# A change to a kernel

A Trainium2 kernel in Tile for eight cores. Each change is traced through the code before it is run; then its result is given, and at the end why.

## The inputs

From the reference program:

~~~python
kernel_name = 'mk_hybrid_d1_jaxref_r8_34913c'
~~~

The reference program's inputs, by name, type and shape, before any split over the cores:

~~~text
L0_attn_a_x: bfloat16 [16, 256, 128]
L0_attn_a_rms_w: bfloat16 [128]
L0_attn_a_in_W: bfloat16 [128, 512]
L0_attn_a_in_b: bfloat16 [512]
L0_attn_a_conv_w: bfloat16 [256, 4]
L0_attn_a_conv_b: bfloat16 [256]
L0_attn_a_A_log: bfloat16 [256, 16]
L0_attn_a_dbc_W: bfloat16 [256, 48]
L0_attn_a_dbc_b: bfloat16 [48]
L0_attn_a_dup_W: bfloat16 [16, 256]
L0_attn_a_dup_b: bfloat16 [256]
L0_attn_a_out_W: bfloat16 [256, 128]
L0_attn_a_out_b: bfloat16 [128]
L0_attn_b_W_in: bfloat16 [512, 128]
L0_attn_b_b_in: bfloat16 [512]
L0_attn_b_W_out: bfloat16 [128, 128]
L0_attn_b_b_out: bfloat16 [128]
L0_ffn_gate_w: bfloat16 [16, 128]
L0_ffn_expert_bias: bfloat16 [16]
L0_ffn_w_gate: bfloat16 [16, 128, 128]
L0_ffn_w_up: bfloat16 [16, 128, 128]
L0_ffn_w_down: bfloat16 [16, 128, 128]
L0_ffn_shared_gate_w: bfloat16 [128, 128]
L0_ffn_shared_up_w: bfloat16 [128, 128]
L0_ffn_shared_down_w: bfloat16 [128, 128]
~~~

## The kernel

This version passes the check below. Lines that stand in the diff are not repeated here, as marked.

~~~python
import numpy as np
import ml_dtypes
import concourse.bass as bass
from concourse import mybir
BF = mybir.dt.bfloat16
F32 = mybir.dt.float32
HF = mybir.dt.float16
# ... lines 8 to 13 stand in the diff
    nc = tc.nc
    V, S, G, T, Q = nc.vector, nc.scalar, nc.gpsimd, nc.tensor, nc.sync
    bf = ml_dtypes.bfloat16
    NB, NT, E = 2, 256, 16
    x_in = ins["L0_attn_a_x"]
    out = outs[0]
    ident_d = nc.inline_tensor(np.eye(128, dtype=np.float32).astype(bf), name="ident_c")
    cst = tc.sbuf_pool(name="cst", bufs=1)
    wk = tc.sbuf_pool(name="wk", bufs=2)
    one = tc.sbuf_pool(name="one", bufs=1)
# ... lines 24 to 30 stand in the diff
        for b in range(NB):
            x0 = cst.tile([128, 2, 128], BF, name=f"x0_{b}")
            Q.dma_start(out=x0[:], in_=x_in[b, :, :].rearrange("(p c) d -> p c d", c=2))
            x0s.append(x0)
        ident = cst.tile([128, 128], BF, name="ident")
        S.dma_start(out=ident[:], in_=ident_d[:, :])
        inW = cst.tile([128, 512], BF, name="inW")
        S.dma_start(out=inW[:], in_=ins["L0_attn_a_in_W"][:, :])
        cwb = wk.tile([128, 256, 4], BF, name="cwb", tag="hc", bufs=4)
        S.dma_start(out=cwb[:], in_=ins["L0_attn_a_conv_w"][:, :].unsqueeze(0).to_broadcast([128, 256, 4]))
        def col(name, key, n):
            t = cst.tile([128, n], BF, name=name)
            Q.dma_start(out=t[:], in_=ins[key][:].rearrange("(n p) -> p n", p=128))
            return t
        rmsw_b = col("rmsw_b", "L0_attn_a_rms_w", 1)
        inb_b = col("inb_b", "L0_attn_a_in_b", 4)
        cvb_b = col("cvb_b", "L0_attn_a_conv_b", 2)
        cwn_b = cst.tile([128, 2, 4], BF, name="cwn_b")
        Q.dma_start(out=cwn_b[:], in_=ins["L0_attn_a_conv_w"][:, :].rearrange("(h p) k -> p h k", p=128))
        dbcW = cst.tile([128, 2, 49], BF, name="dbcW")
        V.memset(dbcW[:], 0.0)
        dsrc = ins["L0_attn_a_dbc_W"][:, :].rearrange("(h p) n -> p h n", p=128)
        S.dma_start(out=dbcW[:, :, 0:16], in_=dsrc[:, :, 0:16])
        S.dma_start(out=dbcW[:, :, 17:49], in_=dsrc[:, :, 16:48])
        dbcb = cst.tile([49, 1], BF, name="dbcb")
        V.memset(dbcb[:], 1.0)
        Q.dma_start(out=dbcb[0:16, :], in_=ins["L0_attn_a_dbc_b"][0:16].rearrange("(n o) -> n o", o=1))
        Q.dma_start(out=dbcb[17:49, :], in_=ins["L0_attn_a_dbc_b"][16:48].rearrange("(n o) -> n o", o=1))
        dupW = cst.tile([17, 256], BF, name="dupW")
        S.dma_start(out=dupW[0:16, :], in_=ins["L0_attn_a_dup_W"][:, :])
        S.dma_start(out=dupW[16:17, :], in_=ins["L0_attn_a_dup_b"][:].rearrange("(o n) -> o n", o=1))
        alog = cst.tile([128, 2, 16], BF, name="alog")
        Q.dma_start(out=alog[:], in_=ins["L0_attn_a_A_log"][:, :].rearrange("(h p) n -> p h n", p=128))
        def bcrow(name, key, n, eng=Q):
            t = cst.tile([128, n], BF, name=name)
            eng.dma_start(out=t[:], in_=ins[key][:].unsqueeze(0).to_broadcast([128, n]))
            return t
        outb = bcrow("outb", "L0_attn_a_out_b", 128, S)
        outW = cst.tile([128, 2, 128], BF, name="outW")
        mhalf = cst.tile([128, 4], F32, name="mhalf")
        G.memset(mhalf[:], -0.5)
        AT4 = []
        for i in range(8):
            t = cst.tile([128, 4, NT], F32, name=f"adec{i}")
# ... lines 75 to 81 stand in the diff
        inb = cst.tile([128, 4], F32, name="inb")
        cwn = cst.tile([128, 2, 4], F32, name="cwn")
        corr = cst.tile([128, 2, 3], F32, name="corr")
        x1b = cst.tile([128, 2], F32, name="x1b")
        dbcbf = cst.tile([49, 1], F32, name="dbcbf")
        negA = cst.tile([128, 2, 16], F32, name="negA")
        WT = {nm: cst.tile([128, 17, 128], BF, name=nm + "_T") for nm in ("w_gate", "w_up", "w_down")}
        WinT = cst.tile([128, 512], BF, name="WinT")
        WoT = cst.tile([128, 128], BF, name="WoT")
        gwT = cst.tile([128, 16], BF, name="gwT")
        eb2 = cst.tile([128, 16], F32, name="eb2")
        bin_r = cst.tile([1, 512], BF, name="bin_r")
        late = {}
        def late_loads():
            Q.dma_start(out=outW[:], in_=ins["L0_attn_a_out_W"][:, :].rearrange("(h p) n -> p h n", p=128))
            late["ebias"] = bcrow("ebias", "L0_ffn_expert_bias", 16)
            late["bout"] = bcrow("bout", "L0_attn_b_b_out", 128)
            V.tensor_scalar(out=eb2[:], in0=late["ebias"][:], scalar1=2.0, scalar2=None, op0=ALU.mult)
            Q.dma_start(out=bin_r[:], in_=ins["L0_attn_b_b_in"][:].rearrange("(o n) -> o n", o=1))
            Q.dma_start_transpose(out=gwT[:], in_=ins["L0_ffn_gate_w"][:, :])
            for nm in ("w_gate", "w_up", "w_down"):
                Q.dma_start_transpose(out=WT[nm][:, 16, :], in_=ins["L0_ffn_shared_" + nm[2:] + "_w"][:, :])
                Q.dma_start_transpose(out=WT[nm][:, 0:16, :].rearrange("d e i -> d (e i)"),
                                      in_=ins["L0_ffn_" + nm][:, :, :].rearrange("e i d -> (e i) d"))
# ... lines 106 to 124 stand in the diff
            for i, (mu, ad) in enumerate(rows):
                V.tensor_scalar(out=ve[:, :, i:i + 1], in0=mv[:, :, 1:2], scalar1=mu, scalar2=ad, op0=ALU.mult, op1=ALU.add)
            rs = wk.tile([128, 2, n], F32, name="rs" + nm)
            G.tensor_tensor(out=rs[:].rearrange("p c n -> p (c n)"), in0=ve[:].rearrange("p c n -> p (c n)"),
                            in1=mhalf[:, 0:2 * n], op=ALU.pow)
            return mv, rs
        def normed(x, mv, rs, i, nm, dt=HF):
            t = wk.tile([128, 2, 128], dt, name=nm, bufs=1 if dt == F32 else 2)
            for c in range(2):
                V.tensor_scalar(out=t[:, c, :], in0=x[:, c, :], scalar1=mv[:, c, 0:1], scalar2=rs[:, c, i:i + 1],
                                op0=ALU.subtract, op1=ALU.mult)
            return t
        def transp2(src, nm):
            ps = pw.tile([128, 2, 128], HF, name="tps" + nm, tag="w")
# ... lines 139 to 157 stand in the diff
            V.tensor_tensor(out=corr[:, :, 1:2], in0=corr[:, :, 2:3], in1=cwn[:, :, 1:2], op=ALU.add)
# ... lines 159 to 218 stand in the diff
                S.activation(out=AT4[g][:, n, 1:], in_=m["dl"][:, hf, 1:], func=AF.Exp,
                             scale=negA[:, hf, 4 * q + n:4 * q + n + 1])
        def mamba_group(m, g):
            hf, q = divmod(g, 4)
            dx, BC = m["dx"], m["BC"]
            if g == 0:
                m["py"] = pa.tile([128, 2, NT], F32, name="py", tag="a")
                m["yg"] = wk.tile([128, 2, NT], HF, name="yg")
            py, yg = m["py"], m["yg"]
# ... lines 228 to 259 stand in the diff
            for c in range(2):
                T.matmul(out=pgt[:, c, :], lhsT=xT[:, 128 * c:128 * c + 128], rhs=gwT[:], start=True, stop=True)
# ... lines 262 to 275 stand in the diff
            V.reciprocal(out=sm[:], in_=sm[:])
            cb = wk.tile([128, 2, 16], HF, name="cb")
            V.scalar_tensor_tensor(out=cb[:], in0=sc[:], scalar=2.826, in1=sm[:].unsqueeze(2).to_broadcast([128, 2, 16]),
                                   op0=ALU.mult, op1=ALU.mult)
# ... lines 280 to 285 stand in the diff
            Q.dma_start(out=cd[:, :], in_=cT[:])
# ... lines 287 to 338 stand in the diff
            P4s = []
            for c in range(2):
# ... lines 341 to 350 stand in the diff
            s2 = wk.tile([128, 2, 32], F32, name="s2")
            V.reduce_sum(out=s2[:], in_=sq[:], axis=AX)
# ... lines 353 to 368 stand in the diff
            X = normed(x, mv, rs, 0, "XB", F32)
# ... lines 370 to 379 stand in the diff
                for j in range(4):
                    ph = pw.tile([128, 2, 256], F32, name="psq", tag="w")
# ... lines 382 to 393 stand in the diff
                d = ds[q // 2]
                o = 2 * (q % 2)
                S.activation(out=l[:], in_=d[:, o:o + 2], func=AF.Ln, bias=1e-4)
                S.activation(out=d[:, o:o + 2], in_=l[:], func=AF.Exp, scale=-2.0)
                for hd in range(2 * q, 2 * q + 2):
                    for qc in range(2):
                        for kc in range(2):
# ... lines 401 to 406 stand in the diff
            gr = wk.tile([128, 2, 16, 8], F32, name="gr", bufs=1)
            V.tensor_tensor(out=gr[:], in0=Gt[:], in1=rd[:].unsqueeze(3).to_broadcast([128, 2, 16, 8]), op=ALU.mult)
            O = wk.tile([128, 2, 16, 8], HF, name="O")
            V.tensor_tensor(out=O[:], in0=pav[:, :, :, 0:8], in1=gr[:], op=ALU.mult)
# ... lines 411 to 421 stand in the diff
        def gather(x, b):
            every = wk.tile([128, 8, 256], BF, name=f"every{b}", tag="dist", bufs=5)
            with tc.collective(replica_groups=[list(range(8))], shared_outs=[every[:]], sems=1) as cc:
                (recv,) = cc.sems
                cc.remote_dma_broadcast_einops(every[:], x[:].rearrange("p c d -> p (c d)"), remote_sem=recv, repeat="R p f -> S p R f")
# ... lines 427 to 471 stand in the diff
~~~

## The check

Each version is built for the chip and then run in the instruction-level simulator with its race detector on. The run must end, and the outputs must be finite and agree with the reference within bounds. A version can fail by a data race, a semaphore race, a deadlock, NaN or inf, wrong values, a read of memory that it has not written, or a refusal by the build. The simulator fills memory that was never written with NaN and refuses most reads of bytes that still belong to an earlier tile. Tile gives a tile its slot at its first write; tiles of one tag take their slots in the order in which the code first writes them, while other ready work may be reordered; a deadlock over slots is found when the kernel is built. The race detector takes semaphore waits and drains, with what follows from them, as order. Queue order serves between TensorE's matmuls and transposes, except in the row-tile case below; on another engine it does not order a compute instruction's write after an earlier compute instruction's read, whatever the distance. It also counts as data races, when nothing orders them, two engines on one PSUM bank and 32-partition quadrant, reads included; two matmuls from different row tiles of one tiling mode into one bank and quadrant; and two Pool instructions in which different Q7 cores both read or both write the same 16 partitions, the cores being counted from each operand's start partition. A wait on an engine's compute instruction covers its earlier compute instructions. Most reads of SBUF or PSUM bytes last written under another tensor's name are refused, padding included.

## Change 1, to the kernel above

~~~diff
--- before.py
+++ after.py
@@ -8,6 +8,7 @@
 ALU = mybir.AluOpType
 AF = mybir.ActivationFunctionType
 AX = mybir.AxisListType.X
+ET = mybir.EngineType
 def input_shard_spec():
     return {"L0_attn_a_x": (("core_a", "core_b", "hbm"), None, None)}
 def kernel(tc, ins, outs):
@@ -24,7 +25,7 @@
     pw = tc.psum_pool(name="pw", bufs=6)
     pa = tc.psum_pool(name="pa", bufs=2)
     with cst as cst, wk as wk, one as one, pw as pw, pa as pa, \
-            tc.manual_schedule(engines={mybir.EngineType.Activation, mybir.EngineType.SP}), \
+            tc.manual_schedule(engines={ET.Activation, ET.SP, ET.DVE, ET.Pool}), \
             nc.allow_low_precision("bf16 operands, fp32 accumulation"), \
             nc.allow_non_contiguous_dma(reason="small parameter loads"):
         x0s = []
@@ -75,7 +76,6 @@
             G.memset(t[:, :, 0:1], 0.0)
             AT4.append(t)
         ones1 = cst.tile([1, 128], BF, name="ones1")
-        G.memset(ones1[:], 1.0)
         identh = cst.tile([128, 128], HF, name="identh")
         rmsw = cst.tile([128, 1], F32, name="rmsw")
         Wc = cst.tile([128, 4, 256], HF, name="Wc")
@@ -106,19 +106,38 @@
             Q.dma_start_transpose(out=WinT[:], in_=ins["L0_attn_b_W_in"][:, :])
             Q.dma_start_transpose(out=WoT[:], in_=ins["L0_attn_b_W_out"][:, :])
         AF_ = cst.tile([128, 2, 2 * 16 * 32 + 2], BF, name="AQK")
-        G.memset(AF_[:], 0.0)
         AQ = AF_[:, 0, 2:1026].rearrange("p (c h r) -> p c h r", c=2, h=16)
         AK = AF_[:, 1, 0:1024].rearrange("p (c h r) -> p c h r", c=2, h=16)
-        G.memset(AQ[:, :, :, 10:12], 1.0)
-        G.memset(AK[:, :, :, 8:10], 0.25)
         Vgs = [cst.tile([128, 2, 16, 9], BF, name=f"Vg{b}") for b in range(NB)]
-        for b in range(NB):
-            G.memset(Vgs[b][:], 1.0)
-        def ln_stats(x, b, nm, rows):
+        def run(main, *fillers):
+            fillers = list(fillers)
+            while True:
+                try:
+                    w = next(main)
+                except StopIteration as e:
+                    return e.value
+                acc = 0.0
+                while acc < w and fillers:
+                    try:
+                        acc += next(fillers[0])
+                    except StopIteration:
+                        fillers.pop(0)
+        def seq(*fs):
+            for f in fs:
+                yield from f
+        def late_memsets():
+            G.memset(ones1[:], 1.0)
+            G.memset(AF_[:], 0.0)
+            G.memset(AQ[:, :, :, 10:12], 1.0)
+            G.memset(AK[:, :, :, 8:10], 0.25)
+            for b in range(NB):
+                G.memset(Vgs[b][:], 1.0)
+        def ln_stats(x, nm, rows):
             st = wk.tile([128, 2, 6], F32, name="st" + nm)
             mv = wk.tile([128, 2, 2], F32, name="mv" + nm)
             for c in range(2):
                 V.bn_stats(out=st[:, c, :], in_=x[:, c, :])
+            for c in range(2):
                 V.bn_aggr(out=mv[:, c, :], in_=st[:, c, :])
             n = len(rows)
             ve = wk.tile([128, 2, n], F32, name="ve" + nm)
@@ -139,19 +158,21 @@
             for c in range(2):
                 T.transpose(out=ps[:, c, :], in_=src[:, c, :], identity=identh[:])
             return ps
-        def pre_a(b):
+        def pre_stats(b):
             x0 = x0s[b]
             e1, e2 = 1e-5, 1e-6
-            mv, rs = ln_stats(x0, b, "A", [(1.0, e1), (1.0 + e2, e1 * e2)])
-            h = normed(x0, mv, rs, 1, "hA")
-            ps = transp2(h, "A")
+            mv, rs = ln_stats(x0, "A", [(1.0, e1), (1.0 + e2, e1 * e2)])
             hT = wk.tile([128, 3 + NT], HF, name="hT")
             V.memset(hT[:, 0:3], 0.0)
-            V.tensor_scalar(out=hT[:, 3:].rearrange("m (p c) -> m c p", c=2), in0=ps[:], scalar1=rmsw[:], scalar2=None, op0=ALU.mult)
             return dict(b=b, x0=x0, mv=mv, rs=rs, hT=hT)
+        def pre_h(m):
+            h = normed(m["x0"], m["mv"], m["rs"], 1, "hA")
+            m["tp"] = transp2(h, "A")
+        def pre_hT(m):
+            V.tensor_scalar(out=m["hT"][:, 3:].rearrange("m (p c) -> m c p", c=2), in0=m["tp"][:], scalar1=rmsw[:], scalar2=None, op0=ALU.mult)
+        def wc(k):
+            V.tensor_tensor(out=Wc[:, k, :], in0=inW[:, 0:256], in1=cwb[:, :, k], op=ALU.mult)
         def consts():
-            for k in range(4):
-                V.tensor_tensor(out=Wc[:, k, :], in0=inW[:, 0:256], in1=cwb[:, :, k], op=ALU.mult)
             V.tensor_copy(out=inb[:], in_=inb_b[:])
             V.tensor_tensor(out=cwn[:], in0=cwn_b[:], in1=inb[:, 0:2].unsqueeze(2).to_broadcast([128, 2, 4]), op=ALU.mult)
             V.tensor_copy(out=corr[:, :, 2:3], in_=cwn[:, :, 0:1])
@@ -159,60 +180,68 @@
             V.tensor_tensor(out=corr[:, :, 0:1], in0=corr[:, :, 1:2], in1=cwn[:, :, 2:3], op=ALU.add)
             V.tensor_tensor(out=x1b[:].unsqueeze(2), in0=corr[:, :, 0:1], in1=cwn[:, :, 3:4], op=ALU.add)
             V.tensor_tensor(out=x1b[:], in0=x1b[:], in1=cvb_b[:], op=ALU.add)
-        def pre_b(m):
-            b, x0, mv, rs, hT = m["b"], m["x0"], m["mv"], m["rs"], m["hT"]
+            V.tensor_copy(out=dbcbf[:], in_=dbcb[:])
+        def pre_px(m):
+            hT = m["hT"]
             px = pw.tile([128, 2, NT], F32, name="px", tag="w")
             for hf in range(2):
                 for k in range(4):
                     T.matmul(out=px[:, hf, :], lhsT=Wc[:, k, 128 * hf:128 * hf + 128], rhs=hT[:, k:k + NT], start=(k == 0), stop=(k == 3))
+            m["px"] = px
+        def pre_x1(m):
+            px = m["px"]
             V.tensor_tensor(out=px[:, :, 0:3], in0=px[:, :, 0:3], in1=corr[:], op=ALU.subtract)
-            x1 = wk.tile([128, 2, NT], HF, name="x1T")
+            x1 = m["x1"] = wk.tile([128, 2, NT], HF, name="x1T")
             for hf in range(2):
                 S.activation(out=x1[:, hf, :], in_=px[:, hf, :], func=AF.Silu, bias=x1b[:, hf:hf + 1])
+        def pre_dbc(m):
+            b, x1 = m["b"], m["x1"]
             pd = pw.tile([49, NT], F32, name="pd", tag="w")
             for hf in range(2):
                 T.matmul(out=pd[:], lhsT=dbcW[:, hf, :], rhs=x1[:, hf, :], start=(hf == 0), stop=(hf == 1))
             dbc = wk.tile([49, NT], HF, name="dbcT")
-            if b == 0:
-                V.tensor_copy(out=dbcbf[:], in_=dbcb[:])
             V.tensor_scalar(out=dbc[:], in0=pd[:], scalar1=dbcbf[:], scalar2=None, op0=ALU.add)
             bcd = nc.dram_tensor(f"bcd{b}", [32, NT], HF)
             Q.dma_start(out=bcd[:, :], in_=dbc[17:49, :])
-            BC = []
+            m["BC"] = BC = []
             for i in range(2):
                 t = wk.tile([128, 16, NT], HF, name=f"bc{i}", tag="bc", bufs=4)
                 for z in range(0, 16, 4):
                     Q.dma_start(out=t[:, z:z + 4, :], in_=bcd[16 * i + z:16 * i + z + 4, :].unsqueeze(0).to_broadcast([128, 4, NT]))
                 BC.append(t)
+            pu = m["pu"] = pw.tile([128, 2, NT], F32, name="pu", tag="w")
+            for hf in range(2):
+                T.matmul(out=pu[:, hf, :], lhsT=dupW[:, 128 * hf:128 * hf + 128], rhs=dbc[0:17, :], start=True, stop=True)
+        def pre_g(m):
             pg = pw.tile([128, 2, NT], F32, name="pg", tag="w")
             for hf in range(2):
-                T.matmul(out=pg[:, hf, :], lhsT=inW[:, 256 + 128 * hf:384 + 128 * hf], rhs=hT[:, 3:], start=True, stop=True)
-            sg = wk.tile([128, 2, NT], HF, name="sgT")
+                T.matmul(out=pg[:, hf, :], lhsT=inW[:, 256 + 128 * hf:384 + 128 * hf], rhs=m["hT"][:, 3:], start=True, stop=True)
+            sg = m["sg"] = wk.tile([128, 2, NT], HF, name="sgT")
             for hf in range(2):
                 S.activation(out=sg[:, hf, :], in_=pg[:, hf, :], func=AF.Silu, bias=inb[:, 2 + hf:3 + hf])
-            base = wk.tile([128, 2, 128], F32, name="baseA")
-            xn = normed(x0, mv, rs, 0, "xnA", F32)
-            G.tensor_tensor(out=base[:], in0=xn[:], in1=x0[:], op=ALU.add)
+        def pre_base(m):
+            base = m["base"] = wk.tile([128, 2, 128], F32, name="baseA")
+            xn = normed(m["x0"], m["mv"], m["rs"], 0, "xnA", F32)
+            G.tensor_tensor(out=base[:], in0=xn[:], in1=m["x0"][:], op=ALU.add)
             G.tensor_tensor(out=base[:], in0=base[:], in1=outb[:].unsqueeze(1).to_broadcast([128, 2, 128]), op=ALU.add)
-            m.update(base=base, x1=x1, sg=sg, dbc=dbc, BC=BC)
-        def mamba_sp(m):
-            dbc, x1 = m["dbc"], m["x1"]
-            pu = pw.tile([128, 2, NT], F32, name="pu", tag="w")
-            for hf in range(2):
-                T.matmul(out=pu[:, hf, :], lhsT=dupW[:, 128 * hf:128 * hf + 128], rhs=dbc[0:17, :], start=True, stop=True)
-            ab = wk.tile([128, 2, NT], F32, name="ab", tag="sq", bufs=1)
-            for hf in range(2):
-                S.activation(out=ab[:, hf], in_=pu[:, hf], func=AF.Abs)
+        def sp_abs(m):
+            m["ab"] = ab = wk.tile([128, 2, NT], F32, name="ab", tag="sq", bufs=1)
+            for hf in range(2):
+                S.activation(out=ab[:, hf], in_=m["pu"][:, hf], func=AF.Abs)
+        def sp_log(m):
+            ab = m["ab"]
             for hf in range(2):
                 S.activation(out=ab[:, hf], in_=ab[:, hf], func=AF.Exp, scale=-1.0)
             for hf in range(2):
                 S.activation(out=ab[:, hf], in_=ab[:, hf], func=AF.Ln, bias=1.0)
-            dl = pw.tile([128, 2, NT], F32, name="dl", tag="w")
-            dx = wk.tile([128, 2, NT], HF, name="dx")
+        def sp_dl(m):
+            pu, ab = m["pu"], m["ab"]
+            m["dl"] = dl = pw.tile([128, 2, NT], F32, name="dl", tag="w")
+            m["dx"] = dx = wk.tile([128, 2, NT], HF, name="dx")
             for hf in range(2):
                 V.scalar_tensor_tensor(out=dl[:, hf], in0=pu[:, hf], scalar=0.0, in1=ab[:, hf], op0=ALU.max, op1=ALU.add)
-                V.tensor_tensor(out=dx[:, hf], in0=dl[:, hf], in1=x1[:, hf], op=ALU.mult)
-            m["dl"], m["dx"] = dl, dx
+            for hf in range(2):
+                V.tensor_tensor(out=dx[:, hf], in0=dl[:, hf], in1=m["x1"][:, hf], op=ALU.mult)
         def mamba_exps(m, g):
             hf, q = divmod(g, 4)
             for n in range(4):
@@ -228,32 +257,43 @@
             bx = wk.tile([128, 4, NT], HF, name="bx", bufs=4)
             V.tensor_tensor(out=bx[:], in0=BC[0][:, 4 * q:4 * q + 4, :],
                             in1=dx[:, hf, :].unsqueeze(1).to_broadcast([128, 4, NT]), op=ALU.mult)
+            yield 0.6
+            if g == 5:
+                V.tensor_tensor(out=yg[:, 0, :], in0=py[:, 0, :], in1=m["sg"][:, 0, :], op=ALU.mult)
             V.tensor_tensor_scan(out=bx[:].rearrange("p n t -> p (n t)"),
                                  data0=AT4[g][:].rearrange("p n t -> p (n t)"),
                                  data1=bx[:].rearrange("p n t -> p (n t)"),
                                  initial=0.0, op0=ALU.mult, op1=ALU.add)
             hc = wk.tile([128, 4, NT], HF, name="hc", bufs=4)
-            eng = V if g in (3, 7) else G
+            eng = V if g == 7 else G
             eng.tensor_tensor(out=hc[:], in0=bx[:], in1=BC[1][:, 4 * q:4 * q + 4, :], op=ALU.mult)
             for n in range(4):
                 T.matmul(out=py[:, hf, :], lhsT=identh[:], rhs=hc[:, n, :],
                          start=(q + n == 0), stop=(q == 3 and n == 3))
-            if q == 3:
-                V.tensor_tensor(out=yg[:, hf, :], in0=py[:, hf, :], in1=m["sg"][:, hf, :], op=ALU.mult)
+            yield 2.2
+        def mamba_scan(m):
+            for g in range(8):
+                yield from mamba_group(m, g)
         def mamba_out(m):
             yg = m["yg"]
+            yield 1.0
+            V.tensor_tensor(out=yg[:, 1, :], in0=m["py"][:, 1, :], in1=m["sg"][:, 1, :], op=ALU.mult)
             po = pw.tile([128, 2, 128], F32, name="po", tag="w")
             for c in range(2):
                 for hf in range(2):
                     T.matmul(out=po[:, c, :], lhsT=yg[:, hf, :].rearrange("d (p c) -> d c p", c=2)[:, c, :], rhs=outW[:, hf, :],
                              start=(hf == 0), stop=(hf == 1))
+            yield 0.8
             x1o = wk.tile([128, 2, 128], F32, name="xres")
             V.tensor_tensor(out=x1o[:], in0=po[:], in1=m["base"][:], op=ALU.add)
             return x1o
-        def ffn_r(x, b, li, last):
-            mv, rs = ln_stats(x, b, "F", [(1.0, 1e-5)])
+        groups = [[16]] + [list(range(i, i + 2)) for i in range(0, 16, 2)]
+        def ffn(x, b, li, last):
+            mv, rs = ln_stats(x, "F", [(1.0, 1e-5)])
+            yield 0.8
             xn = normed(x, mv, rs, 0, "xnF")
             ps = transp2(xn, "F")
+            yield 0.6
             xT = wk.tile([128, 256], HF, name="xTF")
             V.tensor_copy(out=xT[:], in_=ps[:].rearrange("d c p -> d (c p)"))
             pgt = pw.tile([128, 2, 16], F32, name="pgt", tag="w")
@@ -262,14 +302,25 @@
             sc = wk.tile([128, 2, 16], F32, name="sc")
             S.preload_act_table_set("silu_and_others")
             S.activation(out=sc[:], in_=pgt[:], func=AF.Tanh, scale=0.5)
+            sg = wk.tile([128, 17, 256], HF, name="sgF")
+            def gate(g):
+                n = len(g)
+                ph = pw.tile([128, 2, 256], F32, name="ph", tag="w")
+                for i, e in enumerate(g):
+                    T.matmul(out=ph[:, i, :], lhsT=WT["w_gate"][:, e, :], rhs=xT[:], start=True, stop=True)
+                S.activation(out=sg[:, g[0]:g[0] + n, :], in_=ph[:, 0:n, :], func=AF.Silu)
+            for g in groups[:4]:
+                gate(g)
+            yield 0.8
             sel = wk.tile([128, 2, 16], F32, name="sel")
             V.tensor_tensor(out=sel[:], in0=sc[:], in1=eb2[:].unsqueeze(1).to_broadcast([128, 2, 16]), op=ALU.add)
             m8 = wk.tile([128, 2, 8], F32, name="m8")
             rep = wk.tile([128, 2, 16], F32, name="rep")
+            V.tensor_scalar(out=sc[:], in0=sc[:], scalar1=1.0, scalar2=1e-9, op0=ALU.add, op1=ALU.max)
             for c in range(2):
                 V.max(out=m8[:, c, :], in_=sel[:, c, :])
+            for c in range(2):
                 V.match_replace(out=rep[:, c, :], in_to_replace=m8[:, c, :], in_values=sel[:, c, :], imm_value=-3e38)
-            V.tensor_scalar(out=sc[:], in0=sc[:], scalar1=1.0, scalar2=1e-9, op0=ALU.add, op1=ALU.max)
             V.scalar_tensor_tensor(out=sc[:], in0=rep[:], scalar=-1e38, in1=sc[:], op0=ALU.is_lt, op1=ALU.mult)
             sm = wk.tile([128, 2], F32, name="sm")
             V.reduce_sum(out=sm[:], in_=sc[:], axis=AX)
@@ -280,6 +331,7 @@
             pc = pw.tile([16, 256], HF, name="pc", tag="w")
             for c in range(2):
                 T.transpose(out=pc[:, 128 * c:128 * c + 128], in_=cb[:, c, :], identity=identh[:])
+            yield 0.5
             cT = wk.tile([16, 256], HF, name="cT")
             V.tensor_copy(out=cT[:], in_=pc[:])
             cd = nc.dram_tensor(f"cd{b}_{li}", [16, 256], HF)
@@ -287,52 +339,52 @@
             cB = wk.tile([128, 16, 256], HF, name="cB", tag="bc", bufs=4)
             for z in range(0, 16, 4):
                 Q.dma_start(out=cB[:, z:z + 4, :], in_=cd[z:z + 4, :].unsqueeze(0).to_broadcast([128, 4, 256]))
-            return dict(x=x, xT=xT, cB=cB, last=last)
-        groups = [[16]] + [list(range(i, i + 2)) for i in range(0, 16, 2)]
-        def ffn_g(f):
-            xT = f["xT"]
-            sg = wk.tile([128, 17, 256], HF, name="sgF")
-            for g in groups:
-                n = len(g)
-                ph = pw.tile([128, 2, 256], F32, name="ph", tag="w")
-                for i, e in enumerate(g):
-                    T.matmul(out=ph[:, i, :], lhsT=WT["w_gate"][:, e, :], rhs=xT[:], start=True, stop=True)
-                S.activation(out=sg[:, g[0]:g[0] + n, :], in_=ph[:, 0:n, :], func=AF.Silu)
-            f["sg"] = sg
-        def ffn_d(f):
-            x, xT, cB, last, sg = f["x"], f["xT"], f["cB"], f["last"], f["sg"]
+            for g in groups[4:]:
+                gate(g)
             py = pa.tile([128, 2, 128], F32, name="pyF", tag="a")
-            first = True
-            tt = None
-            for gi, g in enumerate(groups):
+            first = [True]
+            def up(g, dst):
                 n = len(g)
                 pu = pw.tile([128, 2, 256], F32, name="puF", tag="w")
                 for i, e in enumerate(g):
                     T.matmul(out=pu[:, i, :], lhsT=WT["w_up"][:, e, :], rhs=xT[:], start=True, stop=True)
-                if g[0] % 4 == 0:
-                    tt = wk.tile([128, 4, 256], HF, name="ttF", bufs=4)
-                o = g[0] % 4
-                V.tensor_tensor(out=tt[:, o:o + n, :], in0=pu[:, 0:n, :], in1=sg[:, g[0]:g[0] + n, :], op=ALU.mult)
-                done = []
-                if g[0] == 16:
-                    done = [16]
-                elif o == 2:
-                    done = list(range(g[0] - 2, g[0] + 2))
-                    V.tensor_tensor(out=tt[:], in0=tt[:], in1=cB[:, g[0] - 2:g[0] + 2, :], op=ALU.mult)
-                for e in done:
-                    for c in range(2):
-                        T.matmul(out=py[:, c, :], lhsT=tt[:, e % 4, 128 * c:128 * c + 128], rhs=WT["w_down"][:, e, :],
-                                 start=first, stop=(e == 15), skip_group_check=True)
-                        first = False
+                V.tensor_tensor(out=dst[:, 0:n, :], in0=pu[:, 0:n, :], in1=sg[:, g[0]:g[0] + n, :], op=ALU.mult)
+            def down(e, src):
+                for c in range(2):
+                    T.matmul(out=py[:, c, :], lhsT=src[:, 128 * c:128 * c + 128], rhs=WT["w_down"][:, e, :],
+                             start=first[0], stop=(e == 15), skip_group_check=True)
+                    first[0] = False
+            tts = wk.tile([128, 1, 256], HF, name="ttS")
+            up(groups[0], tts[:])
+            down(16, tts[:, 0, :])
+            yield 0.3
+            def comb(q, t):
+                V.tensor_tensor(out=t[:], in0=t[:], in1=cB[:, 4 * q:4 * q + 4, :], op=ALU.mult)
+                for i in range(4):
+                    down(4 * q + i, t[:, i, :])
+            pend = []
+            for q in range(4):
+                t = wk.tile([128, 4, 256], HF, name="ttF", bufs=4)
+                up(groups[1 + 2 * q], t[:, 0:2, :])
+                up(groups[2 + 2 * q], t[:, 2:4, :])
+                pend.append((q, t))
+                if q >= 2:
+                    comb(*pend.pop(0))
+                yield 0.3
+            for p in pend:
+                comb(*p)
+            yield 0.8
             xo = wk.tile([128, 2, 128], BF if last else F32, name="xfin" if last else "xres2")
             V.tensor_tensor(out=xo[:], in0=py[:], in1=x[:], op=ALU.add)
             return xo
         def attn_prep(x, b):
             Vg = Vgs[b]
             e1 = 1e-5
-            mv, rs = ln_stats(x, b, "B", [(1.0, e1), (1.0 + e1, e1 * e1)])
+            mv, rs = ln_stats(x, "B", [(1.0, e1), (1.0 + e1, e1 * e1)])
+            yield 1.1
             xn = normed(x, mv, rs, 1, "xnB")
             ps = transp2(xn, "B")
+            yield 0.5
             xT = wk.tile([128, 256], HF, name="xTB")
             V.tensor_copy(out=xT[:], in_=ps[:].rearrange("d c p -> d (c p)"))
             Gt = wk.tile([128, 2, 16, 8], HF, name="Gt")
@@ -341,10 +393,11 @@
                 pp = pw.tile([128, 512], F32, name="pp", tag="w")
                 T.matmul(out=pp[:], lhsT=ones1[:], rhs=bin_r[:], start=True, stop=False)
                 T.matmul(out=pp[:], lhsT=xT[:, 128 * c:128 * c + 128], rhs=WinT[:], start=False, stop=True)
-                P4 = pp[:].rearrange("t (h r i) -> t h r i", h=16, r=4)
-                P4s.append(P4)
-                V.tensor_scalar(out=AQ[:, c, :, 0:8], in0=P4[:, :, 0, :], scalar1=-2.0, scalar2=None, op0=ALU.mult)
-                V.tensor_copy(out=AK[:, c, :, 0:8], in_=P4[:, :, 1, :])
+                P4s.append(pp[:].rearrange("t (h r i) -> t h r i", h=16, r=4))
+            yield 0.6
+            for c in range(2):
+                V.tensor_scalar(out=AQ[:, c, :, 0:8], in0=P4s[c][:, :, 0, :], scalar1=-2.0, scalar2=None, op0=ALU.mult)
+                V.tensor_copy(out=AK[:, c, :, 0:8], in_=P4s[c][:, :, 1, :])
             sq = wk.tile([128, 2, 32, 8], F32, name="sq", tag="sq", bufs=1)
             for i, A_ in enumerate((AQ, AK)):
                 V.tensor_tensor(out=sq[:, i].rearrange("p (c h) r -> p c h r", c=2), in0=A_[:, :, :, 0:8], in1=A_[:, :, :, 0:8], op=ALU.mult)
@@ -353,16 +406,14 @@
             hi = AF_[:, :, 0:1024].rearrange("p s (g r) -> p s g r", r=32)
             V.tensor_copy(out=hi[:, :, :, 10], in_=s2[:])
             V.tensor_tensor(out=hi[:, :, :, 11], in0=s2[:], in1=hi[:, :, :, 10], op=ALU.subtract)
-            AT = []
+            pss = []
             for i, A_ in enumerate((AQ, AK)):
                 ps = pw.tile([128, 4, 256], BF, name="psT", tag="w")
                 for g in range(4):
                     for c in range(2):
                         T.transpose(out=ps[:, g, 128 * c:128 * c + 128],
                                     in_=A_[:, c, 4 * g:4 * g + 4, :].rearrange("p h r -> p (h r)"), identity=ident[:])
-                t = wk.tile([128, 4, 256], BF, name=f"AT{i}", bufs=2)
-                V.tensor_copy(out=t[:], in_=ps[:])
-                AT.append(t)
+                pss.append(ps)
             for c in range(2):
                 S.copy(out=Vg[:, c, :, 0:8], in_=P4s[c][:, :, 2, :])
                 S.copy(out=Gt[:, c, :, :], in_=P4s[c][:, :, 3, :])
@@ -370,10 +421,17 @@
             base = wk.tile([128, 2, 128], F32, name="baseB")
             G.tensor_tensor(out=base[:], in0=X[:], in1=x[:], op=ALU.add)
             G.tensor_tensor(out=base[:], in0=base[:], in1=late["bout"][:].unsqueeze(1).to_broadcast([128, 2, 128]), op=ALU.add)
+            yield 1.0
+            AT = []
+            for i in range(2):
+                t = wk.tile([128, 4, 256], BF, name=f"AT{i}", bufs=2)
+                V.tensor_copy(out=t[:], in_=pss[i][:])
+                AT.append(t)
             return dict(AT=AT, Gt=Gt, Vg=Vg, base=base)
-        def attn_s(m):
+        def attn_s(m, on_act):
             AT = m["AT"]
             ds = m["ds"] = []
+            S.preload_act_table_set("sqrt_and_others")
             for g in range(4):
                 d = wk.tile([128, 4, 2, 256], BF, name="dist", bufs=5)
                 ds.append(d)
@@ -382,12 +440,16 @@
                     for kc in range(2):
                         T.matmul(out=ph[:, kc, :], lhsT=AT[1][32 * j:32 * j + 12, g, 128 * kc:128 * kc + 128],
                                  rhs=AT[0][32 * j:32 * j + 12, g, :], start=True, stop=True)
-                    V.tensor_scalar(out=d[:, j, :, :], in0=ph[:], scalar1=0.0, scalar2=None, op0=ALU.max)
+                    if j in on_act:
+                        S.activation(out=d[:, j, :, :], in_=ph[:], func=AF.Relu)
+                    else:
+                        V.tensor_scalar(out=d[:, j, :, :], in0=ph[:], scalar1=0.0, scalar2=None, op0=ALU.max)
                 S.activation(out=d[:], in_=d[:], func=AF.Sqrt)
+                yield 1.5 if on_act else 0.1
         def attn_w(m):
-            ds, Vg, Gt, base = m["ds"], m["Vg"], m["Gt"], m["base"]
+            ds, Vg = m["ds"], m["Vg"]
             S.preload_act_table_set("natural_log_exp_and_others")
-            pav = pa.tile([128, 2, 16, 9], F32, name="pav", tag="a")
+            pav = m["pav"] = pa.tile([128, 2, 16, 9], F32, name="pav", tag="a")
             first = True
             for q in range(8):
                 l = wk.tile([128, 2, 2, 256], F32, name="lw")
@@ -401,6 +463,8 @@
                             T.matmul(out=pav[:, qc, hd, :], lhsT=d[:, hd % 4, kc, 128 * qc:128 * qc + 128], rhs=Vg[:, kc, hd, :],
                                      start=first, stop=(kc == 1), skip_group_check=True)
                             first = False
+        def attn_post(m):
+            Gt, base, pav = m["Gt"], m["base"], m["pav"]
             rd = wk.tile([128, 2, 16], F32, name="rd")
             V.tensor_scalar(out=rd[:], in0=pav[:, :, :, 8], scalar1=1e-4, scalar2=None, op0=ALU.add)
             V.reciprocal(out=rd[:], in_=rd[:])
@@ -411,11 +475,13 @@
             ps = pw.tile([128, 2, 128], HF, name="tpsO", tag="w")
             for c in range(2):
                 T.transpose(out=ps[:, c, :], in_=O[:, c].rearrange("p h i -> p (h i)"), identity=identh[:])
+            yield 0.6
             OT = wk.tile([128, 2, 128], HF, name="OT")
             V.tensor_copy(out=OT[:], in_=ps[:])
             po = pw.tile([128, 2, 128], F32, name="poB", tag="w")
             for c in range(2):
                 T.matmul(out=po[:, c, :], lhsT=OT[:, c, :], rhs=WoT[:], start=True, stop=True)
+            yield 0.6
             xo = wk.tile([128, 2, 128], F32, name="xres3")
             V.tensor_tensor(out=xo[:], in0=po[:], in1=base[:], op=ALU.add)
             return xo
@@ -427,45 +493,73 @@
                 cc.wait_inc(recv, 16, acquire=[every[:]])
             o = out[:, :, :].rearrange("(r b) (p c) d -> b p r (c d)", b=2, c=2)
             Q.dma_start(out=o[b], in_=every[:])
+        S.preload_act_table_set("silu_and_others")
+        m0 = pre_stats(0)
+        m1 = pre_stats(1)
+        late_memsets()
         V.tensor_copy(out=identh[:], in_=ident[:])
         V.tensor_copy(out=rmsw[:], in_=rmsw_b[:])
-        m0 = pre_a(0)
+        pre_h(m0)
+        wc(0)
+        wc(1)
+        pre_hT(m0)
+        wc(2)
+        wc(3)
+        pre_px(m0)
+        pre_h(m1)
         consts()
-        pre_b(m0)
-        m1 = pre_a(1)
-        pre_b(m1)
+        pre_hT(m1)
+        pre_x1(m0)
+        pre_g(m0)
+        pre_dbc(m0)
+        pre_px(m1)
+        sp_abs(m0)
+        pre_x1(m1)
+        pre_g(m1)
         S.preload_act_table_set("natural_log_exp_and_others")
         S.activation(out=negA[:], in_=alog[:], func=AF.Exp)
         V.tensor_scalar(out=negA[:], in0=negA[:], scalar1=-1.0, scalar2=None, op0=ALU.mult)
-        mamba_sp(m0)
-        mamba_sp(m1)
+        pre_base(m0)
+        sp_log(m0)
+        sp_dl(m0)
+        pre_dbc(m1)
+        pre_base(m1)
         late_loads()
         for g in range(8):
             mamba_exps(m0, g)
-            mamba_group(m0, g)
-        xa = mamba_out(m0)
+            if g == 1:
+                sp_abs(m1)
+                sp_log(m1)
+        scan0 = mamba_scan(m0)
+        for g in range(4):
+            next(scan0)
+        sp_dl(m1)
+        for _ in scan0:
+            pass
         for g in range(8):
             mamba_exps(m1, g)
-        fa = ffn_r(xa, 0, 0, False)
-        ffn_g(fa)
-        xa = ffn_d(fa)
-        for g in range(8):
-            mamba_group(m1, g)
-        xb = mamba_out(m1)
-        aa = attn_prep(xa, 0)
-        fb = ffn_r(xb, 1, 0, False)
-        ffn_g(fb)
-        attn_s(aa)
-        xb = ffn_d(fb)
-        xa = attn_w(aa)
-        ab = attn_prep(xb, 1)
-        attn_s(ab)
-        fa = ffn_r(xa, 0, 1, True)
-        ffn_g(fa)
-        xa = ffn_d(fa)
-        gather(xa, 0)
-        xb = attn_w(ab)
-        fb = ffn_r(xb, 1, 1, True)
-        ffn_g(fb)
-        xb = ffn_d(fb)
+        scan1 = mamba_scan(m1)
+        xa = run(mamba_out(m0), scan1)
+        xa = run(ffn(xa, 0, 0, False), scan1)
+        aa = run(attn_prep(xa, 0), scan1)
+        run(attn_s(aa, (2, 3)), scan1)
+        attn_w(aa)
+        for _ in scan1:
+            pass
+        xb = run(mamba_out(m1))
+        def chain0():
+            x = yield from attn_post(aa)
+            x = yield from ffn(x, 0, 1, True)
+            res["xa"] = x
+        res = {}
+        c0 = chain0()
+        xb = run(ffn(xb, 1, 0, False), c0)
+        ab = run(attn_prep(xb, 1), c0)
+        for _ in c0:
+            pass
+        run(attn_s(ab, ()))
+        gather(res["xa"], 0)
+        attn_w(ab)
+        xb = run(attn_post(ab))
+        xb = run(ffn(xb, 1, 1, True))
         gather(xb, 1)
~~~

### Trace

**Step 1. The diff in order.**
- Header: `ET` is added, and `manual_schedule` goes from {Activation, SP} to {Activation, SP, DVE, Pool}. PE stays outside.
- The Pool memsets of `ones1`, `AF_`, `AQ`, `AK`, `Vgs` move into `late_memsets()`. `run` and `seq` appear.
- `ln_stats` loses `b`, and its loop is split.
- `pre_a`, `pre_b`, `mamba_sp` are cut into `pre_*`, `wc`, `sp_*`. Tags: "w" (6 banks), "sq" (1), "bc" (4).
- `mamba_group` yields, and the `yg[:,0]` product moves to g == 5.
- `ffn_r/g/d` become the generator `ffn`, with tile `ttS` and list `pend` over `ttF` (bufs=4).
- `attn_prep`, `attn_s`, `attn_post` become generators, and some Relu work goes to ACT.
- The driver interleaves `scan1` and then `c0` with main chains.

**Step 2. What the manual set changes.** Under the wider set the instructions of DVE and Pool are issued in the order in which the code emits them. Every data dependence points backwards in that order. The remaining danger is slots: a tile's first write needs a free slot, and if the last use of every holder comes later in the code and has to wait behind that write, the order closes on itself. Each tag is therefore counted by tiles live in code order.

**Step 3. Moved memsets: are the bytes written before being read?** `late_memsets()` runs after `m1 = pre_stats(1)`. The first reads (`ones1` in the matmul for `pp`, `AQ`/`AK` in `attn_prep`, `Vg` in `attn_w`) come much later. `dbcbf` is written in `consts()`, before `pre_dbc(m0)`. `identh` and `rmsw` are written before `pre_h(m0)`. `x1b` and `corr` come from `consts()`, before `pre_x1(m0)`. `negA` is written before `mamba_exps`. All names have their writer first.

**Step 4. Tag "sq", one slot.** `sp_abs(m0)` writes `ab`, whose last use is `sp_dl(m0)`. `sp_abs(m1)` is emitted inside the exps loop at g == 1, after `sp_dl(m0)`. `sp_dl(m1)` follows four steps of `scan0`, before any `attn_prep`. One tile is live at a time.

**Step 5. Tag "a", two slots.** `py` of m0 and `py` of m1 are both live while `mamba_out(m0)` yields 1.0. m0's ends with `yg[:, 1, :]`, then `pyF` takes its slot beside `py` of m1. After it `pav` of `aa` sits beside `py` of m1. `mamba_out(m1)` ends that `py` before `c0` starts. In the last mix `attn_post(aa)` reads `pav` in its first segment, before either `pyF`. Then two `pyF` are live. The count never reaches three.

**Step 6. Tag "bc", four slots.** Two for m0 and two for m1. m0's pair ends with `for _ in scan0`, before the first `cB`. In the last mix only two `cB` are live. At most four.

**Step 7. Tag "w".** In the preamble `pu` of m1, `dl` of m0 and `dl` of m1 overlap, three banks. `attn_prep` holds two `pp` and two `psT`, and `scan1` takes none. That is within six.

**Step 8. Tag of `ttF`, four slots. Does one `ffn` stay within them?** Loop: `t = wk.tile([128, 4, 256], HF, name="ttF", bufs=4)`, two `up` calls, `pend.append((q, t))`, then `if q >= 2: comb(*pend.pop(0))`. After q0 one is live and after q1 two. At q2 the third is written by `up` before `comb` of q0. Peak three, two left at each later yield. Alone this fits.

**Step 9. Do two `ffn` overlap?** `xb = run(ffn(xb, 1, 0, False), c0)` runs one as main, while `c0` contains `attn_post(aa)` and then `ffn(x, 0, 1, True)`. Both allocate `ttF` from `wk`. By hand, with main's yield and what `run` draws from `c0`:
- 0.8 (stats): attn_post 0.6, then 0.6, sum 1.2.
- 0.6 (transpose): ffn' stats, 0.8.
- 0.8 (gates): ffn' 0.6, then 0.8, sum 1.4.
- 0.5 (`pc`): ffn' 0.5, exactly enough.
- 0.3 (`ttS`): ffn' 0.3, its `ttS` segment.
- 0.3 (q0): ffn' q0, 0.3.
- 0.3 (q1): ffn' q1, 0.3.

Main now holds t0, t1 and the filler holds t0', t1'. All four slots are taken, and no `comb` of either has been emitted.

**Step 10. The next segment.** Main resumes at q2. Its first DVE instruction is the `up` write `V.tensor_tensor(out=dst[:, 0:n, :], ...)` into a fifth `ttF`. It needs a slot. t0 is freed only after `comb(0, t0)`: a DVE multiply `V.tensor_tensor(out=t[:], in0=t[:], in1=cB[...])` and the `down` matmuls, both emitted after this `up`. t1 waits on q3's comb, and t0', t1' on filler segments later still.

Could the multiply of `comb` run ahead of the blocked `up`? With DVE left to the scheduler it could, being ready work. With `ET.DVE` in the manual set the multiply stands behind `up` on DVE. The blocked write waits for an instruction behind it on its own engine. PE being free does not help, since the `down` matmuls read what the multiply writes.

Were earlier `ttF` tiles of the first `ffn` (xa, 0, 0) counted? They are all released by then, so they do not alter the count of five against four.

**Step 11. Remaining places.** "dist" has five slots: four `d` of `aa` end in `attn_w(aa)`, then four `d` of `ab` plus `every0` make five. `every1` follows `attn_w(ab)`. `sgF`, `xTF`, `cb`, `cT` and `ttS` have two buffers and two users. The growth from `ttS` is 512 bytes per buffer. ACT reading `ph` with Relu is a legal PSUM read.

**Step 12. Weighing.** One fault stands: five live `ttF` tiles on four slots, with DVE held to code order. It does not depend on timing, because the yield weights are constants evaluated while the kernel is traced. Slot deadlocks are found at build, so it should come before any run-time check. The remaining doubt is how strictly the manual set holds DVE to code order. The forecast is a deadlock over the `ttF` slots.

Verdict before the run: it deadlocks (chance of passing: 7 in 100).

### Result

The version deadlocked.

~~~text
concourse.bass_interp.DeadlockException: Deadlock detected!
Tile ttF_1246 (needed by I-1250, InstTensorTensor from kernel.py::351) is waiting for a slot of tag 'ttF' (without tag= or offset=, a tile's tag is its name) of pool 'wk' (bufs=4); all of that tag's slots are held by ttF_1210, ttF_1219, ttF_1228, ttF_1237.
Tile puF_1301 (needed by I-1302, InstMatmult from kernel.py::350) is waiting for a slot of tag 'w' of pool 'pw' (bufs=6); all of that tag's slots are held by puF_1247, puF_1251, puF_1265, puF_1269, puF_1283, puF_1287.
If the tiles on a line above must be live at the same time, raise bufs= for their tag or give some of them another tag.
Core 0, ins I-1254, InstTensorTensor from kernel.py::351 deadlocked waiting for instruction I-1250, InstTensorTensor from kernel.py::351 to start in instruction I-1254
Core 0, ins I-1255, InstTensorTensor from kernel.py::362 deadlocked waiting for instruction I-1254, InstTensorTensor from kernel.py::351 to start in instruction I-1255
Core 0, ins I-1256, InstMatmult from kernel.py::354 deadlocked waiting for instruction I-1255, InstTensorTensor from kernel.py::362 to complete in instruction I-1256
Core 0, ins I-1257, InstMatmult from kernel.py::354 deadlocked waiting for instruction I-1255, InstTensorTensor from kernel.py::362 to complete in instruction I-1257
Core 0, ins I-1257, InstMatmult from kernel.py::354 deadlocked waiting for instruction I-1256, InstMatmult from kernel.py::354 to start in instruction I-1257
Core 0, ins I-1258, InstMatmult from kernel.py::354 deadlocked waiting for instruction I-1257, InstMatmult from kernel.py::354 to start in instruction I-1258
Core 0, ins I-1259, InstMatmult from kernel.py::354 deadlocked waiting for i
~~~

## Trying a fix

Steps 9 and 10 found it: `ttF_1246`, needed by I-1250, is the fifth tile, and `ttF_1210`, `ttF_1219`, `ttF_1228`, `ttF_1237` hold bufs=4. I-1255 at line 362 is the multiply queued behind it. A repair must emit `comb` before the third `up`; a fifth buffer would cost 2048 bytes per partition.

~~~diff
--- before.py
+++ after.py
@@ -365,10 +365,10 @@
             pend = []
             for q in range(4):
+                if q >= 2:
+                    comb(*pend.pop(0))
                 t = wk.tile([128, 4, 256], HF, name="ttF", bufs=4)
                 up(groups[1 + 2 * q], t[:, 0:2, :])
                 up(groups[2 + 2 * q], t[:, 2:4, :])
                 pend.append((q, t))
-                if q >= 2:
-                    comb(*pend.pop(0))
                 yield 0.3
             for p in pend:
~~~

Each `ffn` now holds at most two `ttF` tiles, inside a segment as well as at a yield, so two interleaved generators need four slots. The `down` order, the yields and the SBUF total stay as they were. The `puF_1301` line should vanish with the blocked DVE write. The remaining risk is a second fault that the build deadlock hid, such as another tag's slots or a race in parts that are left out. Chance of passing: 85 in 100.

The patched version passed the check.

The pass confirms that four `ttF` slots suffice, and no second fault showed; the patched version was not run on a chip. The patch cures the deadlock, keeps the interleaving and gives up one tile of `up` lead before each in-loop `comb`. The cause's "must emit `comb` before the third `up`" is false: it means the first `up` into the third `ttF` tile, and bufs=5 would also break this cycle if SBUF has room.

## Why change 1 failed

The deciding rule comes from the check's text and the code: slots are counted per tag over both generators, and DVE, now in `manual_schedule`, keeps the written order, so a first write that finds every slot held must not stand before the instruction that frees one if that instruction has to wait behind that write. Before the change, `ffn_d` ran as a plain call, emitted the last use of each `tt` before the first write of the next, and DVE was outside the manual set.

On a chip. The build stops while the instructions are being ordered, so no program exists and nothing reaches a chip.

The trace in hindsight. Steps 9 and 10 decided it, and they hold on the count and on the order of `up` and `comb`. Only the end of step 10 is off if "later still" is read against q3: `t0'` is combined in the filler's q2 segment, before main's q3.

Step 7 is false: "`pu` of m1, `dl` of m0 and `dl` of m1 overlap, three banks". The last use of m0's `dl` is `mamba_exps(m0, 7)`, emitted before `sp_dl(m1)`, so m1's `pu` overlaps each `dl` in turn. Step 7 also left the last mix of tag `w` uncounted; the patched version passed with `bufs=6` there. Step 8's "two left at each later yield" fails at the last one: `for p in pend:` combines both tiles before `yield 0.8`. Step 1 misplaces `wc`, which is cut from `consts`. None of these slips touches the fault.

The result settles step 12's doubt about how strictly DVE keeps code order: I-1254 waits for I-1250 to start.

To carry over. When generators that allocate the same tile tag are interleaved on an engine kept in written order, count at each first write the tiles of that tag, over all generators, whose last use comes later in the code. If these and the new tile exceed `bufs`, an instruction that frees a slot must be able to run without waiting behind that write.
